# A change to a kernel

A Trainium2 kernel in raw Bass. Each change is traced through the code before it is run; then its result is given, and at the end why.

## The inputs

From the reference program:

~~~python
kernel_name = 'mk_conv_seq_d2_conv_nchw512_6e242d'
~~~

The reference program's inputs, by name, type and shape:

~~~text
x: float32 [2, 512, 48, 48]
L0_conv_gn_w: float32 [512]
L0_conv_gn_b: float32 [512]
L0_conv_qkv_w: float32 [1536, 512]
L0_conv_qkv_b: float32 [1536]
L0_conv_proj_w: float32 [512, 512]
L0_conv_proj_b: float32 [512]
L1_conv_Wq: float32 [576, 512]
L1_conv_Wk: float32 [576, 512]
L1_conv_Wv: float32 [512, 512]
L1_conv_Wout: float32 [512, 512]
L1_conv_bout: float32 [512]
~~~

## The kernel

This version passes the check below. Parts that the changes do not touch are left out, as marked.

~~~python
from contextlib import ExitStack
import concourse.bass as bass
from concourse import mybir
F32 = mybir.dt.float32
ALU = mybir.AluOpType
ACT = mybir.ActivationFunctionType
AX = mybir.AxisListType
P = 128
SIDE = 48
B, C, HW = 2, 512, SIDE * SIDE
T = B * HW
CT = C // P
D = 64
PAIRS = C // (2 * D)
GROUP = C // 32
CH = 384
NCH = T // CH
TT = CH // P
KT = HW // P
JB = HW // CH
KC = KT // 3
NB = B * PAIRS * JB
# ... lines 23 to 29 stand in the diff
PV_COPY_AT, DEN_TURN_AT, DEN_SPREAD_AT, STORE_AT = 4, 3, 4, 4
OUT_AHEAD = {(0, 2): (0,), (0, 3): (1,), (2, 2): (2,), (2, 3): (3,)}
JOIN_BEHIND = 4
def is_block(t, *numbers):
    return isinstance(t, int) and t in numbers
def sb_(ctx, nc, name, shape, dt=F32):
    return ctx.enter_context(nc.sbuf_tensor(name, shape, dt))
def norm_buffers(ctx, nc, psum, x_sb, par, gmat):
    N = B * CT
    gn = {"x": x_sb, "par": par, "gmat": gmat, "mean": psum[:, 6, 0:N], "pvar": psum[:, 7, 0:N],
          "stats": sb_(ctx, nc, "gn_stats", [P, N, JB, 6]), "mv": sb_(ctx, nc, "gn_mv", [P, N, 2])}
    for name in ("dif", "var", "sd", "rstd", "tmp", "scale", "shift"):
        gn[name] = sb_(ctx, nc, f"gn_{name}", [P, N])
    for name in ("parts_done", "tiles_done", "mean_mm", "dev_done", "var_mm", "var_done", "root_done", "step"):
        gn[name + "_sem"] = ctx.enter_context(nc.semaphore(name))
    gn["x_in"] = [[ctx.enter_context(nc.semaphore(f"x_in{n}_{h}")) for h in range(XH)] for n in range(N)]
    return gn
def norm_part(nc, dve, gn, n, j):
    b, c = divmod(n, CT)
    if j % (JB // XH) == 0:
        dve.wait_ge(gn["x_in"][n][j * XH // JB], 16)
# ... lines 51 to 56 left out
def norm_mean(nc, pe, gn, b):
    s = slice(b * CT, (b + 1) * CT)
# ... lines 59 to 61 left out
def norm_variance(nc, pe, gn, b):
    s = slice(b * CT, (b + 1) * CT)
# ... lines 64 to 66 left out
def norm_root(nc, act, gn, b):
    s = slice(b * CT, (b + 1) * CT)
    act.wait_ge(gn["var_done_sem"], b + 1)
    nc.scalar.activation(gn["sd"][:, s], gn["var"][:, s], ACT.Sqrt).then_inc(gn["root_done_sem"], 1)
def norm_scale(nc, dve, gn, b):
    s = slice(b * CT, (b + 1) * CT)
# ... lines 73 to 83 left out
    in_turn(nc.vector.tensor_tensor(tmp, dif, dif, ALU.mult))
    nc.vector.tensor_tensor(var, tmp, gn["mv"][:, s, 1], ALU.add).then_inc(gn["dev_done_sem"], 1)
    dve.wait_ge(gn["var_mm_sem"], b + 1)
    nc.vector.tensor_scalar(var, pvar, GN_EPS, None, ALU.add).then_inc(gn["var_done_sem"], 1)
    dve.wait_ge(gn["root_done_sem"], b + 1)
    dve.wait_ge(gn["var_done_sem"], b + 1)
    in_turn(nc.vector.reciprocal(rs, sd))
    in_turn(nc.vector.tensor_tensor(tmp, rs, rs, ALU.mult))
    in_turn(nc.vector.tensor_tensor(tmp, tmp, var, ALU.mult))
    in_turn(nc.vector.tensor_scalar(tmp, tmp, -0.5, 1.5, ALU.mult, ALU.add))
    in_turn(nc.vector.tensor_tensor(rs, rs, tmp, ALU.mult))
    in_turn(nc.vector.tensor_tensor(scale, rs, gn["par"]["gn_w"], ALU.mult))
    in_turn(nc.vector.tensor_tensor(tmp, scale, mean, ALU.mult))
    in_turn(nc.vector.tensor_tensor(shift, gn["par"]["gn_b"], tmp, ALU.subtract))
    assert done[0] == (b + 1) * NORM_STEPS
def first_norm_stage(nc, gn, x_d, small, weights, w_in):
    with ExitStack() as ctx:
# ... lines 101 to 103 left out
        def _(sp):
            def load_x(n):
                b, c = divmod(n, CT)
                for h in range(XH):
                    tokens = slice(b * HW + h * HW // XH, b * HW + (h + 1) * HW // XH)
# ... lines 109 to 133 left out
def out_projection(nc, bank, w, att):
    for c in range(CT):
        mm = nc.tensor.matmul(bank, w[c], att[:, c, :], start=(c == 0), stop=(c == CT - 1))
    return mm
def qkv_stage(nc, name, psum, bufs, weights, w_in, qkv, first, stored, norm=None, out_proj=None):
    with ExitStack() as ctx:
        def sem(n):
            return ctx.enter_context(nc.semaphore(f"{name}_{n}"))
        xc, att, res, qk, vo = bufs["xc"], bufs["att"], bufs["res"], bufs["qk"], bufs["vo"]
        emb, bias, bv = qkv["emb"], qkv["bias"], qkv["bv"]
        if out_proj:
            att_in = [out_proj["early"]["att_in"], out_proj["early"]["att_in1"]]
            res_in = [out_proj["early"]["res_in"], sem("res_in1")]
        xc_ready = sem("xc_ready")
        out_mm = sem("out_mm")
        qk_mm = sem("qk_mm")
        v_mm = sem("v_mm")
        qk_out = sem("qk_out")
        qk_read = sem("qk_read") if emb else qk_out
        v_done = sem("v_done")
        q_stored, k_stored, v_stored, x_stored = stored["q"], stored["k"], stored["v"], stored["x"]
        emb_mm, emb_copied = sem("emb_mm"), sem("emb_copied")
        block = ctx.enter_context(nc.Block())
        MT = 2 * CT
        def qk_bank(m):
            return psum[:, m % 4, 0:CH]
        def v_bank(p, tt):
            return psum[:, 4 + (TT * p + tt) % 2, 0:C]
        def out_bank(m):
            return psum[:, 6 + m % 2, 0:CH]
# ... lines 164 to 172 left out
        def emb_rows(i, m):
            return bufs["emb_parts"][:, m, bass.ds(i % JB * (CH // SIDE), CH // SIDE)].unsqueeze(2)\
                .broadcast_to([P, CH // SIDE, SIDE])
        def emb_cols(m):
            return bufs["emb_parts"][:, m, SIDE:2 * SIDE].unsqueeze(1).broadcast_to([P, CH // SIDE, SIDE])
        @block.sync
        def _(sp):
# ... lines 180 to 185 left out
            def load_first():
                sp.wait_ge(q_stored, 16 * JB)
                sp.wait_ge(k_stored, 16 * JB)
                for p in range(2):
                    sp.dma_start(first["qst"][p][:, :], qkv["qk"][0, :, p * CH:(p + 1) * CH])\
                        .then_inc(first["q_in"][p], 16)
                for c in range(KC):
                    sp.dma_start(first["kst"][:, c * CH:(c + 1) * CH], qkv["qk"][CT, :, c * CH:(c + 1) * CH])\
                        .then_inc(first["k_in"][c], 16)
# ... lines 195 to 198 left out
            def pair(it, last):
                for p in range(2):
# ... lines 201 to 212 left out
                    for half, stored in ((0, q_stored), (1, k_stored)):
                        sp.wait_ge(qk_out, MT * i + CT * (half + 1))
                        sp.dma_start(qkv["qk"].rearrange("m p t -> p m t")[:, half * CT:(half + 1) * CT, tokens(i)],
                                     qk[half][:, :, :]).then_inc(stored, 16)
# ... lines 217 to 221 left out
        def _(pe):
# ... lines 223 to 234 left out
            if emb:
                pe.wait_ge(w_in[emb["w_at"]], 16)
                pe.wait_ge(w_in[emb["x_at"]], 16)
                for m in range(MT):
                    mm = nc.tensor.matmul(psum[:, 4 + m // 4, (m % 4) * P:(m % 4) * P + 2 * SIDE],
                                          emb["w"][:, m * P:(m + 1) * P], emb["x"][:, :], start=True, stop=True)
                mm.then_inc(emb_mm, 1)
            def pair(it, last):
                for p in range(2):
                    i = 2 * it + p
                    pe.wait_ge(xc_ready, CT * (i + 1))
                    for m in range(MT):
# ... lines 247 to 252 left out
                        for c in range(CT):
                            mm = nc.tensor.matmul(qk_bank(m), qkv["w"][:, c, m * P:(m + 1) * P], xc[p][:, c, :],
                                                  start=(c == 0), stop=(c == CT - 1))
                        mm.then_inc(qk_mm, 1)
# ... lines 257 to 264 left out
                    for tt in range(TT):
# ... lines 266 to 269 left out
                        for c in range(CT):
                            mm = nc.tensor.matmul(v_bank(p, tt), xc[p][:, c, tt * P:(tt + 1) * P], qkv["wv"][:, c, :],
                                                  start=(c == 0), stop=(c == CT - 1))
                        mm.then_inc(v_mm, 1)
# ... lines 274 to 277 left out
        def _(act):
            if emb:
                act.wait_ge(emb_mm, 1)
                nc.scalar.activation(bufs["emb_parts"][:, :, :].rearrange("p (a m) t -> p a m t", a=2),
                                     psum[:, 4:6, :].rearrange("p a (m t) -> p a m t", m=4)[:, :, :, 0:2 * SIDE],
                                     ACT.Copy).then_inc(emb_copied, 1)
            def pair(it, last):
                for p in range(2):
                    i = 2 * it + p
                    for m in range(MT):
                        half, mt = divmod(m, CT)
                        if mt == 0 and not is_block(i, 0):
# ... lines 290 to 293 left out
                    if norm and is_block(i, 1):
                        norm_root(nc, act, norm, 1)
# ... lines 296 to 298 left out
        def _(dve):
            def input_chunk(i, p):
                if out_proj:
                    dve.wait_ge(res_in[p], 16 * (i // 2 + 1))
                if not is_block(i, 0, 1):
# ... lines 304 to 306 left out
                for c in range(CT):
                    if out_proj:
                        if is_block(i, 0):
# ... lines 310 to 312 left out
                        d = nc.vector.scalar_tensor_tensor(out=xc[p][:, c, :],
                                                           in0=psum[:, c, 0:CH] if is_block(i, 0) else out_bank(c),
                                                           scalar=out_proj["bias"][:, c:c + 1], in1=res[p][:, c, :],
                                                           op0=ALU.add, op1=ALU.add)
                    else:
                        n = bass.ds(i // JB * CT + c, 1)
                        d = nc.vector.tensor_scalar(xc[p][:, c, :], norm["x"][:, c, tokens(i)], norm["scale"][:, n],
                                                    norm["shift"][:, n], ALU.mult, ALU.add)
                    d.then_inc(xc_ready, 1)
            def add_cols(i, m):
                half, mt = divmod(m, CT)
                dve.wait_ge(qk_read, MT * i + m + 1)
                nc.vector.tensor_tensor(image(qk[half][:, mt, :]), image(qk[half][:, mt, :]), emb_cols(m), ALU.add)\
# ... lines 326 to 329 left out
            def pair(it, last):
                for p in range(2):
                    i = 2 * it + p
                    for m in range(MT):
                        half, mt = divmod(m, CT)
                        if emb:
                            if mt == 0 and not is_block(i, 0):
                                dve.wait_ge((q_stored, k_stored)[half], 16 * i)
                            dve.wait_ge(qk_mm, MT * i + m + 1)
                            nc.vector.tensor_tensor(image(qk[half][:, mt, :]), image(qk_bank(m)), emb_rows(i, m),
                                                    ALU.add).then_inc(qk_read, 1)
# ... lines 341 to 344 left out
                        if norm and is_block(i, 1):
                            for k in range(m * CT * JB // MT, (m + 1) * CT * JB // MT):
                                norm_part(nc, dve, norm, CT + k // JB, k % JB)
                    if norm and is_block(i, 1):
                        norm_tiles(nc, dve, norm, 1)
                    if not (last and p == 1):
                        input_chunk(i + 1, 1 - p)
                    if norm and is_block(i, 1):
                        norm_scale(nc, dve, norm, 1)
                    for tt in range(TT):
                        if tt == 0 and not is_block(i, 0, 1):
                            dve.wait_ge(v_stored[p], 16 * it)
                        dve.wait_ge(v_mm, TT * i + tt + 1)
                        if bv is not None and is_block(i, 0):
                            dve.wait_ge(w_in[qkv["bv_at"]], 16)
                        if bv is not None:
                            d = nc.vector.tensor_tensor(vo[p][:, tt, :], v_bank(p, tt), bv[:, :], ALU.add)
# ... lines 362 to 365 left out
def output_stage(nc, name, psum, bufs, early, bias, att_d, res_d, out_d):
    with ExitStack() as ctx:
        def sem(n):
            return ctx.enter_context(nc.semaphore(f"{name}_{n}"))
        xc, att, res = bufs["xc"], bufs["att"], bufs["res"]
        w, w_in = early["w"], early["w_in"]
        att_in = [early["att_in"], early["att_in1"]]
        res_in = [early["res_in"], sem("res_in1")]
        out_mm, summed = sem("out_mm"), sem("summed")
        stored = [sem(f"stored{p}") for p in range(2)]
# ... lines 376 to 378 left out
        def bank(p, m):
            return psum[:, CT * p + m, 0:CH]
        @block.sync
        def _(sp):
            sp.dma_start(res[1][:, :, :], rows(res_d, 1)).then_inc(res_in[1], 16)
            with sp.Fori(0, NCH // 2 - 1) as it:
                for p in range(2):
                    i = 2 * it + p
                    sp.wait_ge(out_mm, CT * (i + 1))
                    sp.dma_start(att[p][:, :, :], rows(att_d, i + 2)).then_inc(att_in[p], 16)
# ... lines 389 to 391 left out
        def _(act):
            with act.Fori(0, NCH // 2) as it:
                for p in range(2):
                    act.wait_ge(summed, CT * (2 * it + p + 1))
                    act.dma_start(rows(out_d, 2 * it + p), xc[p][:, :, :]).then_inc(stored[p], 16)
            for p in range(2):
                act.wait_ge(stored[p], 16 * (NCH // 2))
        @block.tensor
        def _(pe):
            pe.wait_ge(w_in, 16)
            def pair(it):
                for p in range(2):
                    i = 2 * it + p
                    if is_block(i, 0):
# ... lines 406 to 409 left out
                    if not is_block(i, 0, 1):
# ... lines 411 to 418 left out
        def _(dve):
            def pair(it):
                for p in range(2):
                    i = 2 * it + p
                    dve.wait_ge(res_in[p], 16 * (it + 1))
                    if not is_block(i, 0, 1):
                        dve.wait_ge(stored[p], 16 * it)
                    for m in range(CT):
                        dve.wait_ge(out_mm, CT * i + m + 1)
                        nc.vector.scalar_tensor_tensor(out=xc[p][:, m, :], in0=bank(p, m), scalar=bias[:, m:m + 1],
                                                       in1=res[p][:, m, :], op0=ALU.add, op1=ALU.add)\
                            .then_inc(summed, 1)
# ... lines 431 to 443 stand in the diff
        v_in = [sem(f"v_in{c}") for c in range(KC)]
        scored = sem("scored")
        copied = sem("copied")
        maxed = sem("maxed")
        folded = sem("folded")
        turned = sem("turned")
        reduced = sem("reduced")
        broadcast = sem("broadcast")
        mx_ready = sem("mx_ready")
        dve_shifted, pool_shifted = sem("dve_shifted"), sem("pool_shifted")
        exp_done = sem("exp_done")
        paired = sem("paired")
        weighed, pv_done = sem("weighed"), sem("pv_done")
# ... lines 457 to 462 stand in the diff
        def slot(t, s):
            return KT * t + s + 1
        def scored_count(g):
            return 2 * KT + g
        def pv_count(t, c):
            return 2 * KC + KC * t + c + 1
        def maxed_count(t, s):
            return (KT - 2) * t + s - 1
        def group(t, c):
            return KC * t + c + 1
        def before(t, n):
            return isinstance(t, int) and t < n
        def live(t):
            return not isinstance(t, int) or 0 <= t < NB
        def last(t):
            return isinstance(t, int) and t == NB - 1
        def s_banks(k):
# ... lines 480 to 491 stand in the diff
        def shift_part(engine, par, c, q0, q1):
            x = prob[par][:, :, 3 * c:3 * c + 3, q0:q1]
            m = mx[par][:, :, q0:q1].unsqueeze(2).broadcast_to([P, 2, 3, q1 - q0])
            return engine.tensor_tensor(x, x, m, ALU.subtract)
        def blocks(engine, body):
            for t in range(4):
                body(t, t % 2)
            with engine.Fori(0, (NB - 4) // 2) as it:
                for p in range(2):
                    body(2 * it + 4 + p, p)
            for t in range(NB, NB + 3):
                body(t, t % 2)
        @block.sync
        def _(sp):
            sp.wait_ge(stored_before["v"][0], 16 * (NCH // 2))
            sp.wait_ge(stored_before["v"][1], 16 * (NCH // 2))
            sp.wait_ge(stored_before["q"], 16 * NCH)
            sp.wait_ge(stored_before["k"], 16 * NCH)
            def loads(b, hp):
                pair = b * PAIRS + hp
                for j in range(JB):
                    t = pair * JB + j
                    if not before(t, 2):
                        sp.wait_ge(scored, scored_count(slot(t - 2, KT - 1)))
                        sp.dma_start(
                            qst[j % 2][:, :],
                            qk_d[bass.ds(hp, 1), :, bass.ds(b * HW + j * CH, CH)].rearrange("m p t -> p (m t)"))\
                            .then_inc(q_in[j % 2], 16)
                    if j == 0 and not before(t, 1):
                        for c in range(KC):
                            sp.wait_ge(scored, scored_count(slot(t - 1, 3 * c + 2)))
                            sp.dma_start(
                                kst[:, c * CH:(c + 1) * CH],
                                qk_d[bass.ds(PAIRS + hp, 1), :, bass.ds(b * HW + c * CH, CH)]
                                .rearrange("m p t -> p (m t)")).then_inc(k_in[c], 16)
                    if j == 1:
                        for c in range(KC):
                            sp.wait_ge(pv_done, pv_count(t - 2, c))
                            sp.dma_start(
                                vst[:, 3 * c:3 * c + 3, :],
                                v_d[bass.ds(b * HW + c * CH, CH), bass.ds(hp * P, P)]
# ... lines 533 to 537 left out
            for p in range(2):
                sp.wait_ge(stored[p], 16 * (NB // (2 * B)))
            for dst, src, signal in next_loads:
                sp.dma_start(dst, src).then_inc(signal, 16)
        @block.tensor
        def _(pe):
            pe.sem_inc(scored, 2 * KT)
            pe.sem_inc(pv_done, 2 * KC)
            def bank_free(t, c, k):
                if c > 0 or not before(t, 1):
                    pe.wait_ge(copied, slot(t, 3 * (c - 1) + k) if live(t) else slot(NB - 1, KT - 1))
                if c == BROADCAST_AT + 1 and not before(t, 1) and live(t - 1):
                    pe.wait_ge(mx_ready, 3 * (t - 1) + k + 1)
# ... lines 551 to 560 stand in the diff
                    for r in range(3):
                        mm = nc.tensor.transpose(psum[:, 2 * r + e, CH:512], fold[:, e, r * P:(r + 1) * P], ident)
                mm.then_inc(turned, 1)
            def broadcast_max(t, c):
                for r in range(3):
                    bank_free(t + 1, c, r)
                    pe.wait_ge(reduced, 3 * t + r + 1)
                    for e in range(2):
                        mm = nc.tensor.transpose(psum[:, 2 * r + e, CH:512],
                                                 mcol[:, e, r:r + 1].broadcast_to([P, P]), ident)
                mm.then_inc(broadcast, 1)
# ... lines 572 to 583 stand in the diff
                    pe.wait_ge(q_in[par], 16 * (t // 2 + 1))
                if k == 0:
                    pe.wait_ge(k_in[c], 16 * (t // JB + 1))
                for e in range(2):
                    rows = slice(e * D, (e + 1) * D)
                    mm = nc.tensor.matmul(psum[:, 2 * k + e, 0:CH], kst[rows, (3 * c + k) * P:(3 * c + k + 1) * P],
                                          qst[par][rows, :], start=True, stop=True, tile_position=(e * D, 0))
                mm.then_inc(scored, 1)
            def weigh(t, par, c):
                if c == 0 and not before(t, 1):
                    pe.wait_ge(pv_copied, t)
                pe.wait_ge(v_in[c], 16 * (t // JB + 1))
                pe.wait_ge(exp_done, 2 * group(t, c))
                for kt in range(3 * c, 3 * c + 3):
                    for d in range(0, P, 32):
                        mm = nc.tensor.matmul(psum[d:d + 32, 6, 0:CH], vst[:, kt, d:d + 32],
                                              prob[par][:, d // D, kt, :], start=(kt == 0), stop=(kt == KT - 1),
                                              tile_position=(0, d))
                if c == KC - 1:
                    mm.then_inc(weighed, 1)
            def add_keys(t, par, c):
                if c == 0 and not before(t, 1):
                    pe.wait_ge(den_copied, t)
# ... lines 607 to 611 left out
                for n, tiles in enumerate(rounds):
                    for i, tile in enumerate(tiles):
                        r = i * P // len(tiles)
                        mm = nc.tensor.matmul(psum[r:r + 32, 7, 0:CH], ones[:, :], tile, start=(c == 0 and n == 0),
                                              stop=(c == KC - 1 and (n == len(rounds) - 1 or r % D > 0)), tile_position=(0, r))
                mm.then_inc(pv_done, 1)
            def first_out_tiles(tiles):
                pe.wait_ge(ahead["w_in"], 16)
                pe.wait_ge(ahead["att_in"], 16)
                for m in tiles:
                    w = [ahead["w"][:, c, m * P:(m + 1) * P] for c in range(CT)]
                    out_projection(nc, psum[:, m, 0:CH], w, ahead["att"]).then_inc(ahead["out_mm"], 1)
            def body(t, par):
                for c in range(KC):
# ... lines 626 to 636 stand in the diff
                            bank_free(t, c, k)
                            scores(t, par, c, k)
                    if c == TURN_AT and not before(t, 1) and live(t - 1):
                        bank_free(t, c, 2)
                        turn(t - 1)
                    tv, pv, cv = behind(t, par, c, PV_LAG)
                    if live(tv):
                        weigh(tv, pv, cv)
                    if not live(t) and (t - NB, c) in OUT_AHEAD:
                        bank_free(t, c, 2)
                        first_out_tiles(OUT_AHEAD[t - NB, c])
                    if live(tv):
# ... lines 649 to 651 left out
        def _(act):
            def copy(t, par, s):
                c, k = divmod(s, 3)
                if s < 3:
                    act.wait_ge(scored, scored_count(slot(t, s)))
                else:
                    act.wait_ge(maxed, maxed_count(t, s))
                if c == TURN_AT and not before(t, 1):
                    act.wait_ge(reduced, 3 * (t - 1) + k + 1)
                if not before(t, 2):
                    act.wait_ge(pv_done, pv_count(t - 2, c))
                nc.scalar.activation(prob[par][:, :, s, :], s_banks(k)[:, :, 0:CH], ACT.Copy).then_inc(copied, 1)
            def copy_max(t, par, r):
                if r == 0:
                    act.wait_ge(broadcast, t + 1)
                    if not before(t, 2):
                        act.wait_ge(dve_shifted, group(t - 2, KC - 1))
                        act.wait_ge(pool_shifted, group(t - 2, KC - 1))
                nc.scalar.activation(mx[par][:, :, r * P:(r + 1) * P], s_banks(r)[:, :, CH:512], ACT.Copy)\
                    .then_inc(mx_ready, 1)
            def exponential(t, par, c, e):
                act.wait_ge(dve_shifted, group(t, c))
                if not last(t):
# ... lines 675 to 708 stand in the diff
                        if c == BROADCAST_AT and not before(t, 1) and live(t - 1):
                            copy_max(t - 1, 1 - par, k)
                    for e in range(2):
# ... lines 712 to 722 stand in the diff
            act.wait_ge(stored_before["k"], 16 * NCH)
            if stored_before["x"]:
                act.wait_ge(stored_before["x"][0], 16 * (NCH // 2))
                act.wait_ge(stored_before["x"][1], 16 * (NCH // 2))
            blocks(act, body)
            for p in range(2):
                act.wait_ge(stored[p], 16 * (NB // 2))
        @block.gpsimd
        def _(pool):
            def body(t, par):
                for c in range(KC):
                    if c == 0:
                        pool.wait_ge(mx_ready, 3 * (t + 1))
                    pool.wait_ge(copied, slot(t, 3 * c + 2))
                    pool.wait_ge(dve_shifted, group(t, c))
                    if c == JOIN_BEHIND and live(t + 2):
                        pool.wait_ge(maxed, maxed_count(t + 2, 2))
                    shift_part(nc.gpsimd, par, c, SHIFT_DVE[c], CH).then_inc(pool_shifted, 1)
            with pool.Fori(0, NB // 2 - 1) as it:
                for par in range(2):
                    body(2 * it + par, par)
            body(NB - 2, 0)
        @block.vector
        def _(dve):
            def reduce(t, r):
                dve.wait_ge(turned, t + 1)
                if not before(t, 1):
                    dve.wait_ge(broadcast, t)
                nc.vector.tensor_reduce(mcol[:, :, r], s_banks(r)[:, :, CH:512], AX.X, ALU.max).then_inc(reduced, 1)
            def maximum(t, par, s):
                r = run[s % 2]
                dve.wait_ge(scored, scored_count(slot(t, s)))
                if s == 3:
                    dve.wait_ge(copied, slot(t, 2))
# ... lines 757 to 761 left out
            def join_copies(t, par):
                dve.wait_ge(copied, slot(t, 1))
                if not before(t, 1):
# ... lines 765 to 767 left out
            def fold_slots(t):
                dve.wait_ge(maxed, maxed_count(t, KT - 1))
                if not before(t, 1):
                    dve.wait_ge(turned, t)
                nc.vector.tensor_tensor(fold[:, :, :], run[0][:, :, :], run[1][:, :, :], ALU.max).then_inc(folded, 1)
            def pair_tiles(t, par, c):
                dve.wait_ge(exp_done, 2 * group(t, c))
                if c >= 2 or not before(t, 1):
                    dve.wait_ge(pv_done, pv_count(t, c - 2))
                nc.vector.tensor_tensor(two_tiles[c % 2][:, :, :], prob[par][:, :, 3 * c, :],
                                        prob[par][:, :, 3 * c + 1, :], ALU.add).then_inc(paired, 1)
            def shift(t, par, c):
                if c == 0:
# ... lines 781 to 824 stand in the diff
                            maximum(t, par, 3 * c + k)
                    if c == KC - 1 and live(t):
                        fold_slots(t)
                    ts, ps, cs = behind(t, par, c, SHIFT_LAG)
                    if live(ts):
                        shift(ts, ps, cs)
            blocks(dve, body)
def program(nc, x, params, qkv_w, qkv_bv, proj_w, w1, w1v, w1e, wout, emb, consts, out):
    def dram(name, shape, dt=F32):
        return nc.dram_tensor(name, shape, dt, kind="Internal").ap()
    qk_d = dram("qk_scratch", (2 * CT, P, T))
# ... lines 836 to 841 stand in the diff
        par_sb = sb_(ctx, nc, "par_sb", [P, 2 * CT + 2 * CT + CT + CT])
        ones, gmat, ident = const_sb[:, 0:32], const_sb[:, 32:32 + P], const_sb[:, 32 + P:32 + 2 * P]
        par = {"gn_w": par_sb[:, 0:CT], "gn_b": par_sb[:, CT:2 * CT], "qkv_b": par_sb[:, 2 * CT:4 * CT],
               "proj_b": par_sb[:, 4 * CT:5 * CT], "bout": par_sb[:, 5 * CT:6 * CT]}
        kst = sb_(ctx, nc, "kst", [P, HW])
        qst = [sb_(ctx, nc, f"qst{i}", [P, CH]) for i in range(2)]
        first = [{"kst": kst, "qst": qst,
                  "k_in": [ctx.enter_context(nc.semaphore(f"k_in{c}_{layer}")) for c in range(KC)],
                  "q_in": [ctx.enter_context(nc.semaphore(f"q_in{p}_{layer}")) for p in range(2)]}
                 for layer in range(2)]
        stored = {stage: {"q": ctx.enter_context(nc.semaphore(f"q_stored_{stage}")),
                          "k": ctx.enter_context(nc.semaphore(f"k_stored_{stage}")),
                          "v": [ctx.enter_context(nc.semaphore(f"v_stored{p}_{stage}")) for p in range(2)],
                          "x": [ctx.enter_context(nc.semaphore(f"x_stored{p}_{stage}")) for p in range(2)]
# ... lines 856 to 858 left out
        def chunk_bufs(c2, stage, early, qkv):
            def two(name, shape):
                return [sb_(c2, nc, f"{name}{i}_{stage}", shape) for i in range(2)]
            def second(name):
                return sb_(c2, nc, f"{name}1_{stage}", [P, CT, CH])
            return {"xc": two("xc", [P, CT, CH]),
                    "att": [early["att"], early["att1"]] if early else None,
                    "res": [early["res"], second("resc")] if early else None,
                    "qk": two("qk", [P, CT, CH]) if qkv else None,
                    "vo": two("vo", [P, TT, C]) if qkv else None}
        def rows(d, i):
            return d.rearrange("(c p) t -> p c t", p=P)[:, :, i * CH:(i + 1) * CH]
        def early_loads(c1, stage, w, res_d):
            early = {"w": sb_(c1, nc, f"wo_{stage}", [P, CT, C]), "att": sb_(c1, nc, f"attc0_{stage}", [P, CT, CH]),
                     "att1": sb_(c1, nc, f"attc1_{stage}", [P, CT, CH]),
                     "res": sb_(c1, nc, f"resc0_{stage}", [P, CT, CH])}
            for signal in ("w_in", "att_in", "res_in", "out_mm", "att_in1"):
                early[signal] = c1.enter_context(nc.semaphore(f"{signal}_{stage}"))
            return early, [(early["w"][:, :, :], weights(w), early["w_in"]),
                           (early["att"][:, :, :], rows(att_d, 0), early["att_in"]),
                           (early["att1"][:, :, :], rows(att_d, 1), early["att_in1"]),
                           (early["res"][:, :, :], rows(res_d, 0), early["res_in"])]
        def attention(layer, next_loads, ahead, stored_before):
            with ExitStack() as c2:
                def two(name, shape, dt=F32):
                    return [sb_(c2, nc, f"{name}{i}_{layer}", shape, dt) for i in range(2)]
                bufs = {"vst": sb_(c2, nc, f"vst_{layer}", [P, KT, P]), "prob": two("prob", [P, 2, KT, CH]),
                        "run": two("run", [P, 2, CH]), "fold": sb_(c2, nc, f"fold_{layer}", [P, 2, CH]),
# ... lines 887 to 897 stand in the diff
            x_sb = sb_(c1, nc, "x_sb", [P, CT, T])
            wq = sb_(c1, nc, "wq0", [P, CT, 3 * C])
            bv = sb_(c1, nc, "bv0", [P, C])
            gn = norm_buffers(c1, nc, psum, x_sb, par, gmat)
            w = weights(qkv_w)
            w_in = semaphores(c1, "l0", 4)
            first_norm_stage(nc, gn, x, [(const_sb[:, :], consts), (par_sb[:, :], params)],
                             [(wq[:, :, 0:C], w[:, :, 0:C]), (wq[:, :, C:2 * C], w[:, :, C:2 * C]), (wq[:, :, 2 * C:3 * C], w[:, :, 2 * C:3 * C]),
                              (bv[:, :], qkv_bv.partition_broadcast(P))], w_in)
            qkv_stage(nc, "l0", psum, chunk_bufs(c1, "l0", None, True), [], w_in,
                      {"w": wq[:, :, 0:2 * C], "w_at": (0, 1), "wv": wq[:, :, 2 * C:3 * C], "wv_at": 2,
                       "bias": par["qkv_b"], "bv": bv, "bv_at": 3, "emb": None, "qk": qk_d, "v": v_d}, first[0], stored["l0"], norm=gn)
        with ExitStack() as c1:
            early, loads = early_loads(c1, "l1", proj_w, x)
            we = sb_(c1, nc, "we1", [P, 2 * C])
            em = sb_(c1, nc, "em1", [P, 2 * SIDE])
            we_in, em_in, wq_in, wk_in, wv_in = semaphores(c1, "l1", 5)
            attention(0, [(we[:, :], w1e, we_in), (em[:, :], emb, em_in)] + loads, early, stored["l0"])
            wq = sb_(c1, nc, "wq1", [P, CT, 2 * C])
            wv = sb_(c1, nc, "wv1", [P, CT, C])
            bufs = chunk_bufs(c1, "l1", early, True)
            bufs["emb_parts"] = sb_(c1, nc, "emb_parts", [P, 2 * CT, 2 * SIDE])
            qkv_stage(nc, "l1", psum, bufs,
# ... lines 921 to 923 left out
                      {"w": wq, "w_at": (3, 4), "wv": wv, "wv_at": 5, "bias": None, "bv": None,
                       "emb": {"w": we, "w_at": 0, "x": em, "x_at": 1}, "qk": qk_d, "v": v_d}, first[1], stored["l1"],
                      out_proj={"w": early["w"], "w_at": 2, "bias": par["proj_b"], "att": att_d, "res": x,
                                "dst": h_d, "early": early})
        with ExitStack() as c1:
            early, loads = early_loads(c1, "l2", wout, h_d)
            attention(1, loads, early, stored["l1"])
            output_stage(nc, "l2", psum, chunk_bufs(c1, "l2", early, False), early, par["bout"], att_d, h_d, out)
# ... lines 932 to 949 left out
def kernel(x, L0_conv_gn_w, L0_conv_gn_b, L0_conv_qkv_w, L0_conv_qkv_b, L0_conv_proj_w, L0_conv_proj_b,
# ... lines 951 to 956 left out
    qkv_w = np.asarray(L0_conv_qkv_w).reshape(8, D, 3, C).transpose(3, 2, 0, 1).reshape(C, 3 * C)
    qkv_b = np.asarray(L0_conv_qkv_b).reshape(8, D, 3).transpose(2, 0, 1).reshape(3 * C)
    wqk = np.concatenate([np.asarray(L1_conv_Wq), np.asarray(L1_conv_Wk)], 1)
    we = np.zeros((P, 2 * C), np.float32)
    we[0:D] = wqk[C:C + D]
# ... lines 962 to 981 left out
~~~

## The check

Each version is built for the chip and then run in the instruction-level simulator with its race detector on. The run must end, and the outputs must be finite and agree with the reference within bounds. A version can fail by a data race, a semaphore race, a deadlock, NaN or inf, wrong values, a read of memory that it has not written, or a refusal by the build. The simulator fills memory that was never written with NaN and refuses most reads of bytes that still belong to an earlier tile.

## Change 1, to the kernel above

~~~diff
--- before.py
+++ after.py
@@ -23,7 +23,7 @@
 SCALE = float(D) ** -0.5
 GN_EPS = 1e-5
 NORM_STEPS = 10
-XH = 2
+XH = 1
 SHIFT_DVE = [208, 208, 208, 304, 208, 208]
 SHIFT_LAG, EXP_LAG, PAIR_LAG, PV_LAG = 8, 9, 11, 11
 TURN_AT, BROADCAST_AT = 0, 1
@@ -431,13 +431,14 @@
             pair(0)
             with dve.Fori(1, NCH // 2) as it:
                 pair(it)
-def attention_stage(nc, name, psum, bufs, qk_d, v_d, att_d, next_loads, ahead, first, stored_before):
+def attention_stage(nc, name, psum, bufs, qk_d, v_d, att_d, next_loads, ahead, first, stored_before, den_d, inv_d):
     with ExitStack() as ctx:
         def sem(n):
             return ctx.enter_context(nc.semaphore(f"{name}_{n}"))
         kst, qst, vst, prob = first["kst"], first["qst"], bufs["vst"], bufs["prob"]
         run, fold, mx, mcol = bufs["run"], bufs["fold"], bufs["mx"], bufs["mcol"]
         den, dsum, dcol, dwide = bufs["den"], bufs["dsum"], bufs["dcol"], bufs["dwide"]
+        parts, inv = bufs["parts"], bufs["inv"]
         pvr, ob, two_tiles = bufs["pvr"], bufs["ob"], bufs["two_tiles"]
         ones, ident = bufs["ones"], bufs["ident"]
         q_in, k_in = first["q_in"], first["k_in"]
@@ -457,6 +458,8 @@
         den_copied, pv_copied = sem("den_copied"), sem("pv_copied")
         den_turned, den_summed, inverted = sem("den_turned"), sem("den_summed"), sem("inverted")
         widened, spread = sem("widened"), sem("spread")
+        den_stored, parts_in = sem("den_stored"), sem("parts_in")
+        inv_stored, inv_in = sem("inv_stored"), sem("inv_in")
         normed = sem("normed")
         stored = [sem(f"stored{p}") for p in range(2)]
         block = ctx.enter_context(nc.Block())
@@ -480,12 +483,10 @@
             return psum[:, 2 * k:2 * k + 2, :]
         pv_bank = psum[:, 6, 0:CH]
         den_bank = psum[:, 7, 0:CH]
-        def turned_den(t):
-            if live(t + 3):
-                return psum[:, 0:3, CH:512]
-            return psum[:, 4, 0:CH].rearrange("p (r x) -> p r x", r=3)
-        def spread_part(t, r):
-            return psum[:, r, CH:512] if live(t + 3) else psum[:, 5, r * P:(r + 1) * P]
+        def draining(t):
+            return isinstance(t, int) and t >= NB
+        def tail_count(t):
+            return t - (NB - 4)
         def behind(t, par, c, lag):
             d = (lag - c + KC - 1) // KC
             return t - d, (par + d) % 2, c - lag + d * KC
@@ -551,10 +552,10 @@
                 if c > BROADCAST_AT + 1 and not live(t) and live(t - 1):
                     pe.wait_ge(mx_ready, 3 * t)
             def spare_free(t, c):
-                if c == DEN_TURN_AT + 1 and not before(t, 3) and live(t - 3):
-                    pe.wait_ge(den_summed, 2 * (t - 2))
-                if c == DEN_SPREAD_AT + 1 and not before(t, 3) and live(t - 3):
-                    pe.wait_ge(normed, 3 * (t - 2))
+                if c == DEN_TURN_AT + 1 and draining(t):
+                    pe.wait_ge(den_summed, t - 2)
+                if c == DEN_SPREAD_AT + 1 and draining(t):
+                    pe.wait_ge(normed, t - 2)
             def turn(t):
                 pe.wait_ge(folded, t + 1)
                 for e in range(2):
@@ -572,12 +573,12 @@
             def turn_den(t):
                 pe.wait_ge(den_copied, t + 1)
                 for r in range(3):
-                    mm = nc.tensor.transpose(turned_den(t)[:, r, :], den[:, r * P:(r + 1) * P], ident)
+                    mm = nc.tensor.transpose(psum[:, 4, r * P:(r + 1) * P], den[:, r * P:(r + 1) * P], ident)
                 mm.then_inc(den_turned, 1)
             def spread_den(t):
-                pe.wait_ge(widened, t + 1)
+                pe.wait_ge(widened, tail_count(t))
                 for r in range(3):
-                    mm = nc.tensor.transpose(spread_part(t, r), dwide[:, r, :], ident)
+                    mm = nc.tensor.transpose(psum[:, 5, r * P:(r + 1) * P], dwide[:, r, :], ident)
                 mm.then_inc(spread, 1)
             def scores(t, par, c, k):
                 if c == 0 and k == 0:
@@ -626,11 +627,11 @@
                     spare_free(t, c)
                     if c == BROADCAST_AT and not before(t, 1) and live(t - 1):
                         broadcast_max(t - 1, c)
-                    if c == DEN_TURN_AT and not before(t, 3) and live(t - 3):
-                        bank_free(t, c, 1)
+                    if c == DEN_TURN_AT and draining(t):
+                        bank_free(t, c, 2)
                         turn_den(t - 3)
-                    if c == DEN_SPREAD_AT and not before(t, 3) and live(t - 3):
-                        bank_free(t, c, 1)
+                    if c == DEN_SPREAD_AT and draining(t):
+                        bank_free(t, c, 2)
                         spread_den(t - 3)
                     if live(t):
                         for k in range(3):
@@ -675,34 +676,60 @@
                     act.wait_ge(pool_shifted, group(t, c))
                 x = prob[par][:, e, 3 * c:3 * c + 3, :]
                 nc.scalar.activation(x, x, ACT.Exp, scale=SCALE).then_inc(exp_done, 1)
-            def copy_weighted(t):
+            def copy_weighted(t, par):
                 act.wait_ge(weighed, t + 1)
-                if not before(t, 1):
-                    act.wait_ge(normed, 3 * t)
-                nc.scalar.activation(pvr[:, :], pv_bank, ACT.Copy).then_inc(pv_copied, 1)
+                if not before(t, 2):
+                    act.wait_ge(normed, t - 1)
+                nc.scalar.activation(pvr[par][:, :], pv_bank, ACT.Copy).then_inc(pv_copied, 1)
             def copy_den(t):
                 act.wait_ge(pv_done, pv_count(t, KC - 1))
-                if not before(t, 1):
-                    act.wait_ge(den_turned, t)
+                if is_block(t, NB - 2, NB - 1):
+                    act.wait_ge(den_turned, tail_count(t - 1))
+                elif not before(t, 1):
+                    act.wait_ge(den_stored, 16 * t)
                 nc.scalar.activation(den[:, :], den_bank, ACT.Copy).then_inc(den_copied, 1)
             def widen(t):
                 act.wait_ge(inverted, t + 1)
-                if not before(t, 1):
-                    act.wait_ge(spread, t)
+                if t > NB - 3:
+                    act.wait_ge(spread, tail_count(t - 1))
                 nc.scalar.activation(dwide.rearrange("p r (e i) -> p r e i", e=2),
                                      dcol[:, :, :].unsqueeze(3).broadcast_to([P, 3, 2, D]), ACT.Copy)\
                     .then_inc(widened, 1)
+            def store_den(t, par):
+                act.wait_ge(den_copied, t + 1)
+                act.dma_start(den_d[par], den[0:P:32, :]).then_inc(den_stored, 16)
+            def load_parts(t, par):
+                act.wait_ge(den_stored, 16 * (t + 1))
+                if not before(t, 1):
+                    act.wait_ge(den_summed, t)
+                act.dma_start(parts[:, :], den_d[par].rearrange("x (r p) -> p (x r)", p=P),
+                              allow_slow_non_contiguous=True).then_inc(parts_in, 16)
+            def store_inverse(t, par):
+                act.wait_ge(inverted, t + 1)
+                act.dma_start(inv_d[par].rearrange("r e p -> p (r e)"), dcol[:, :, :].rearrange("p r e -> p (r e)"),
+                              allow_slow_non_contiguous=True).then_inc(inv_stored, 16)
+            def load_inverse(t, par):
+                act.wait_ge(inv_stored, 16 * (t + 1))
+                if not before(t, 1):
+                    act.wait_ge(normed, t)
+                for e in range(2):
+                    act.dma_start(inv[e * D:(e + 1) * D, :].rearrange("i (r p) -> i r p", p=P),
+                                  inv_d[par, :, e, :].partition_broadcast(D)).then_inc(inv_in, 16)
             def store(t, par):
                 pair = t // JB
                 pair_row, j_off = (pair % PAIRS) * P, (pair // PAIRS) * HW + (t % JB) * CH
-                act.wait_ge(normed, 3 * (t + 1))
+                act.wait_ge(normed, t + 1)
                 act.dma_start(att_d[bass.ds(pair_row, P), bass.ds(j_off, CH)], ob[par][:, :])\
                     .then_inc(stored[par], 16)
             def body(t, par):
                 for c in range(KC):
                     te, pe_, ce = behind(t, par, c, EXP_LAG)
+                    if c == 0 and live(t) and not before(t, 3):
+                        load_parts(t - 3, 1 - par)
+                    if c == 2 and not before(t, 4) and live(t - 1):
+                        load_inverse(t - 4, par)
                     for k in range(3):
-                        if k == 2 and c == DEN_TURN_AT and not before(t, 3) and live(t - 3):
+                        if k == 2 and c == DEN_TURN_AT and draining(t):
                             widen(t - 3)
                         if live(t):
                             copy(t, par, 3 * c + k)
@@ -712,11 +739,17 @@
                         if live(te):
                             exponential(te, pe_, ce, e)
                         if e == 0 and c == PV_COPY_AT and not before(t, 2) and live(t - 2):
-                            copy_weighted(t - 2)
+                            copy_weighted(t - 2, par)
                     if c == PV_COPY_AT and not before(t, 2) and live(t - 2):
                         copy_den(t - 2)
-                    if c == STORE_AT and not before(t, 3) and live(t - 3):
+                    if c == STORE_AT and not before(t, 4) and live(t - 1):
+                        store(t - 4, par)
+                    if c == STORE_AT and draining(t):
                         store(t - 3, 1 - par)
+                    if c == KC - 1 and live(t) and not before(t, 2):
+                        store_den(t - 2, par)
+                    if c == KC - 1 and live(t) and not before(t, 3):
+                        store_inverse(t - 3, 1 - par)
             act.wait_ge(stored_before["v"][0], 16 * (NCH // 2))
             act.wait_ge(stored_before["v"][1], 16 * (NCH // 2))
             act.wait_ge(stored_before["q"], 16 * NCH)
@@ -781,44 +814,60 @@
                     dve.wait_ge(mx_ready, 3 * (t + 1))
                 dve.wait_ge(copied, slot(t, 3 * c + 2))
                 shift_part(nc.vector, par, c, 0, CH if last(t) else SHIFT_DVE[c]).then_inc(dve_shifted, 1)
-            def sum_den(t, k):
-                parts = slice(0, 2) if k == 0 else slice(2, 3)
-                dve.wait_ge(den_turned, t + 1)
-                if live(t + 3):
-                    dve.wait_ge(scored, scored_count(slot(t + 3, 3 * DEN_TURN_AT + k)))
+            def sum_parts(t):
+                dve.wait_ge(parts_in, 16 * (t + 1))
                 if not before(t, 1):
                     dve.wait_ge(inverted, t)
-                groups = turned_den(t).rearrange("p r (e o i) -> p r e o i", e=2, o=2)[:, parts, :, :, 0]
-                nc.vector.tensor_reduce(dsum[:, parts, :], groups, AX.X, ALU.add).then_inc(den_summed, 1)
-            def invert(t):
-                dve.wait_ge(den_summed, 2 * (t + 1))
+                nc.vector.tensor_reduce(dsum[:, :, :], parts[:, :].rearrange("p (e o r) -> p r e o", e=2, o=2), AX.X,
+                                        ALU.add).then_inc(den_summed, 1)
+            def invert_parts(t):
+                dve.wait_ge(den_summed, t + 1)
                 if not before(t, 1):
-                    dve.wait_ge(widened, t)
+                    dve.wait_ge(inv_stored, 16 * t)
                 nc.vector.reciprocal(dcol[:, :, :], dsum[:, :, :]).then_inc(inverted, 1)
-            def norm(t, par, r):
-                q = slice(r * P, (r + 1) * P)
-                dve.wait_ge(spread, t + 1)
-                if live(t + 3):
-                    dve.wait_ge(scored, scored_count(slot(t + 3, 3 * DEN_SPREAD_AT + r // 2)))
+            def norm_loaded(t, par):
+                dve.wait_ge(inv_in, 32 * (t + 1))
                 dve.wait_ge(pv_copied, t + 1)
                 if not before(t, 2):
                     dve.wait_ge(stored[par], 16 * (t // 2))
-                nc.vector.tensor_tensor(ob[par][:, q], spread_part(t, r), pvr[:, q], ALU.mult).then_inc(normed, 1)
+                nc.vector.tensor_tensor(ob[par][:, :], inv[:, :], pvr[par][:, :], ALU.mult).then_inc(normed, 1)
+            def sum_turned(t):
+                dve.wait_ge(den_turned, tail_count(t))
+                dve.wait_ge(inverted, t)
+                turned_den = psum[:, 4, 0:CH].rearrange("p (r e o i) -> p r e o i", r=3, e=2, o=2)
+                nc.vector.tensor_reduce(dsum[:, :, :], turned_den[:, :, :, :, 0], AX.X, ALU.add).then_inc(den_summed, 1)
+            def invert_turned(t):
+                dve.wait_ge(den_summed, t + 1)
+                if t == NB - 3:
+                    dve.wait_ge(inv_stored, 16 * t)
+                else:
+                    dve.wait_ge(widened, tail_count(t - 1))
+                nc.vector.reciprocal(dcol[:, :, :], dsum[:, :, :]).then_inc(inverted, 1)
+            def norm_spread(t, par):
+                dve.wait_ge(spread, tail_count(t))
+                dve.wait_ge(pv_copied, t + 1)
+                dve.wait_ge(stored[par], 16 * (t // 2))
+                nc.vector.tensor_tensor(ob[par][:, :], psum[:, 5, 0:CH], pvr[par][:, :], ALU.mult).then_inc(normed, 1)
             def body(t, par):
                 for c in range(KC):
                     tp, pp, cp = behind(t, par, c, PAIR_LAG)
                     if live(tp) and not last(tp):
                         pair_tiles(tp, pp, cp)
+                    if c == 3 and not before(t, 4) and live(t - 1):
+                        norm_loaded(t - 4, par)
+                    if c == DEN_TURN_AT and draining(t):
+                        sum_turned(t - 3)
+                        invert_turned(t - 3)
+                    if c == DEN_SPREAD_AT and draining(t):
+                        norm_spread(t - 3, 1 - par)
                     for k in range(3):
+                        if c == 4 and live(t) and not before(t, 3):
+                            if k == 1:
+                                sum_parts(t - 3)
+                            if k == 2:
+                                invert_parts(t - 3)
                         if c == TURN_AT and not before(t, 1) and live(t - 1):
                             reduce(t - 1, k)
-                        if c == DEN_TURN_AT and k < 2 and not before(t, 3) and live(t - 3):
-                            sum_den(t - 3, k)
-                            if k == 1:
-                                invert(t - 3)
-                        if c == DEN_SPREAD_AT and k < 2 and not before(t, 3) and live(t - 3):
-                            for r in ((0, 1), (2,))[k]:
-                                norm(t - 3, 1 - par, r)
                         if c == 1 and k == 0 and live(t):
                             join_copies(t, par)
                         if c > 0 and live(t):
@@ -836,6 +885,8 @@
     v_d = dram("v_scratch", (T, C))
     att_d = dram("att_scratch", (C, T))
     h_d = dram("h_scratch", (C, T))
+    den_d = dram("den_scratch", (2, 4, CH))
+    inv_d = dram("inv_scratch", (2, 3, 2, P))
     with ExitStack() as ctx:
         psum = ctx.enter_context(nc.psum_tensor("psum", [P, 8, 512], F32))
         const_sb = sb_(ctx, nc, "const_sb", [P, 32 + 2 * P])
@@ -887,11 +938,12 @@
                         "mx": two("mx", [P, 2, CH]), "mcol": sb_(c2, nc, f"mcol_{layer}", [P, 2, 3]),
                         "den": sb_(c2, nc, f"den_{layer}", [P, CH]), "dsum": sb_(c2, nc, f"dsum_{layer}", [P, 3, 2]),
                         "dcol": sb_(c2, nc, f"dcol_{layer}", [P, 3, 2]),
-                        "dwide": sb_(c2, nc, f"dwide_{layer}", [P, 3, P]), "pvr": sb_(c2, nc, f"pvr_{layer}", [P, CH]),
+                        "dwide": sb_(c2, nc, f"dwide_{layer}", [P, 3, P]), "pvr": two("pvr", [P, CH]),
+                        "parts": sb_(c2, nc, f"parts_{layer}", [P, 12]), "inv": sb_(c2, nc, f"inv_{layer}", [P, CH]),
                         "ob": two("ob", [P, CH]), "two_tiles": two("two_tiles", [P, 2, CH]),
                         "ones": ones, "ident": ident}
                 attention_stage(nc, f"att{layer}", psum, bufs, qk_d, v_d, att_d, next_loads, ahead,
-                                first[layer], stored_before)
+                                first[layer], stored_before, den_d, inv_d)
         def semaphores(c1, stage, n):
             return [c1.enter_context(nc.semaphore(f"w_in{i}_{stage}")) for i in range(n)]
         with ExitStack() as c1:
~~~

### Trace

1. Constants: HW=2304, JB=6, KT=18, KC=6, NB=48, tail_count(t)=t−44. The hunks:
- `XH` 2→1: one x load and one `x_in` semaphore per n.
- `attention_stage` gains `den_d`, `inv_d`, `parts`, `inv`.
- New semaphores `den_stored`, `parts_in`, `inv_stored`, `inv_in`.
- `turned_den` and `spread_part` give way to `draining` and `tail_count`.
- `spare_free` acts only for t≥48, with new counts.
- `turn_den` writes bank 4, `spread_den` bank 5.
- The PE body calls both only when draining.
- ACT: `pvr[par]`, new waits in `copy_den` and `widen`, four DMA helpers, `normed` counts one per block.
- ACT body: new call sites.
- DVE: `sum_parts`, `invert_parts`, `norm_loaded` and three tail versions.
- DRAM `den_d` (2,4,384), `inv_d` (2,3,2,128).
- SBUF: second `pvr`, `parts` [128,12], `inv` [128,384].

2. `XH=1`: `j % 6 == 0` waits on `x_in[n][0] >= 16`, and `tokens` spans all 2304. The wait covers j=0..5.

3. Space in layer 0, bytes per partition: prob 110592, vst 9216, run 6144, fold 3072, mx 6144, den 1536, dwide 1536, pvr 3072, inv 1536, ob 3072, two_tiles 6144, kst 9216, qst 3072, constants 1248, early 26624, we and em 4480. The sum is 196704 plus about 120 of small tiles, some 16 KB under 208 KiB.

4. Ranges, with the loop covering bodies 4..47.
- `store_den(t-2)`: bodies 2..47, blocks 0..45.
- `load_parts`, `sum_parts`, `invert_parts`, `store_inverse` (t−3): bodies 3..47, blocks 0..44.
- `load_inverse`, `norm_loaded`, `store(t-4)`: bodies 4..48, blocks 0..44.
- Tail path: bodies 48..50, blocks 45..47.
Every block is normed and stored once. Block 45 is stored to `den_d[1]` although no `load_parts(45)` exists. Step 9 follows this.

5. Layouts and operands. `den[0:P:32, :]` is rows 0, 32, 64, 96, stepping partitions in dim 0 only; shape [4,384] matches `den_d[par]`. The pattern `"x (r p) -> p (x r)"` has x stride 384 and r stride 128 with count 3, giving 12 columns. `(e o r)` splits x into e and o, and the reduce over o fills `dsum[p,r,e]`. `inv_d` "p (r e)" receives `dcol`. `inv[e*64:(e+1)*64]` gets `inv_d[par,:,e,:]` on 64 partitions; the Trainium skill, "DMA: Bandwidth & Descriptors", allows a repeating source. No DMA touches PSUM or casts. The element-wise DMAs have 1536 and 768 descriptors in all, far under the limit. `norm_spread` has one PSUM input.

6. Steady state, block 10.
- `copy_den(10)`, body 12 c=4, waits `den_stored >= 160`, so `store_den(9)` has finished reading `den`.
- `store_den(10)`, c=5, waits `den_copied >= 11`. It overwrites `den_d[0]`, last read by `load_parts(8)`. At c=0 `load_parts(9)` waited `den_summed >= 9`, which follows `parts_in >= 144`.
- `load_parts(10)`, body 13, waits `den_stored >= 176` and `den_summed >= 10`.
- `sum_parts(10)` waits `parts_in >= 176` and `inverted >= 10`; `invert_parts(10)` waits `den_summed >= 11` and `inv_stored >= 160`.
- `store_inverse(10)`, body 13 c=5, waits `inverted >= 11`. `inv_d[0]` was last read by `load_inverse(8)`; `load_inverse(9)` at c=2 waited `normed >= 9`.
- `load_inverse(10)`, body 14, waits `inv_stored >= 176` and `normed >= 10`; `norm_loaded(10)` waits `inv_in >= 352`, `pv_copied >= 11`, `stored[0] >= 80`.
- `copy_weighted(12)` rewrites `pvr[0]` after `normed >= 11`.
Block 0 writes `den_d[0]`, `parts`, `inv_d[0]` and `inv` before each first read, by the same chain.

7. Can different increments meet a wait? Each of `den_stored`, `parts_in`, `inv_stored` has one DMA in flight, since the next issue sits behind a wait on the full count. `inv_in` has two, waited only at multiples of 32, and the next pair is held by `normed`. These counts are unambiguous.

8. Is there a cycle? ACT at c=4 of body t needs `norm_loaded(t-4)`, DVE c=3. That needs ACT's c=2 load, `pv_copied` from body t-2, and before it `pair_tiles(t-2, 4)`, whose exponential ACT issues at c=1. ACT at c=5 needs `inverted` from DVE c=4, k=2, which needs only earlier ACT work.
Tail, body 48: `turn_den(45)` waits `den_copied >= 46` (body 47), `copied` at the last slot and `mx_ready >= 144`, so banks 4 and 5 have no reader left. `sum_turned(45)` waits `den_turned >= 1`; `invert_turned(45)` waits `inv_stored >= 720`, met by `store_inverse(44)`. Then `widened`=1, `spread`=1, `norm_spread(45)` with `stored[1] >= 352` (22 odd blocks 1..43). `spare_free` waits `den_summed >= 46` at c=4 and `normed >= 46` at c=5, before body 49 rewrites banks 4 and 5. `invert_turned(46)` waits `widened >= 1` and `widen(46)` waits `spread >= 1`. All counts are reached.

9. Who guards `den` at the change from DRAM path to tail? Body 47, c=5: `act.dma_start(den_d[par], den[0:P:32, :]).then_inc(den_stored, 16)` for block 45 brings the count to 736. Body 48, c=4: `copy_den(46)` writes `den[:, :]`. There `is_block(t, NB - 2, NB - 1)` is true, so it runs `act.wait_ge(den_turned, tail_count(t - 1))` and the `elif` with `den_stored` is skipped. The other waits on `den_stored` are `load_parts(44)` at 720 and `copy_den(45)` at 720. No printed line waits for 736. `den_turned >= 1` orders only the PE read of `den`.

10. Does an indirect chain close it? `store_inverse(44)` is issued after `store_den(45)` on the same queue, and ACT waits `inv_stored >= 720` in `load_inverse(44)` before `copy_den(46)`. That is another DMA's semaphore. The Trainium skill, "DMA: Bandwidth & Descriptors", states that completion is not FIFO per issuing engine, that the semaphore write is strongly ordered only within one SDMA engine, and that a shared queue does not replace a wait on the DMA's own semaphore. On the chip the later 16-engine DMA may in practice cover the earlier one's engines, but no semaphore edge exists from the `store_den(45)` read to the write. The same unwaited DMA also leaves `den` to later allocations and `den_d[1]` to layer 1; the closing waits name `stored[p]` only.

11. Weighing. Space, layouts, counts and the tail's PSUM banks close, and values would be right because block 45's stored copy is never read. The one open item is the DMA read of `den` rows 0, 32, 64, 96 by `store_den(45)` against the ScalarE write in `copy_den(46)`, present on every schedule at body 48 of layer 0's attention. The forecast is a data race there. A pass needs the detector to order DMAs of one queue; a refusal of one of the new access patterns is a smaller possibility.

Verdict before the run: it fails with a data race (chance of passing: 27 in 100).

### Result

The version failed with a semaphore race.

~~~text
SemaphoreRace: The program ends on core 0 but no engine of the core is ordered after these semaphore increments. Wait for each on core 0 before the program ends (a plain Pool drain also waits for Pool's own DMAs):
  semaphore $192 att0_den_stored: Activation (I-3706) (incremented it to 736)
  semaphore $241 att1_den_stored: Activation (I-8615) (incremented it to 736)
~~~

## Trying a fix

Step 9 already found this fault: `store_den(45)` raises `den_stored` to 736 and nothing waits for that count. The message names it in both layers, `att0_den_stored` ($192, I-3706) and `att1_den_stored` ($241, I-8615). `copy_den(46)` must wait for 736 before it overwrites `den`.

~~~diff
--- before.py
+++ after.py
@@ -686,4 +686,6 @@
                 if is_block(t, NB - 2, NB - 1):
                     act.wait_ge(den_turned, tail_count(t - 1))
+                    if t == NB - 2:
+                        act.wait_ge(den_stored, 16 * t)
                 elif not before(t, 1):
                     act.wait_ge(den_stored, 16 * t)
~~~

For t = 46 the wait is 16 * 46 = 736, exactly the last increment, and its DMA was issued one body earlier, so no deadlock arises. Block 47 must skip it, since 752 is never reached. The wait orders ScalarE after the read of `den` and the write of `den_d[1]` in both layers. `parts_in`, `inv_stored` and `inv_in` already have final waits. The remaining risk is a second fault behind the reported one, in a left-out line or in wrong values. Chance of passing: 88 in 100.

The patched version passed the check.

The run confirms that a wait for 736 in `copy_den(46)` clears the message in both layers; the patched version was not run on a chip. The patch adds the missing wait on the semaphore that the message names. The cause's "must wait for 736 before it overwrites `den`" is too strong: the message asks for a wait before the program ends. No other printed place needs mending.

## Why change 1 failed

The deciding rule comes from the message: some engine of the core must be ordered after each DMA's semaphore increment before the program ends. Before the change `den` was read by TensorE alone, in `turn_den`, and `den_turned` ordered each rewrite, so no DMA increment on it could stay open.

On a chip the fault is likely harmless (not run). The Trainium skill, "DMA: Bandwidth & Descriptors", states that a completion increment lands after every earlier write of its SDMA engine, that a 128-partition tile uses all 16 engines, and that an earlier descriptor of a queue has finished reading once a later one completes. The later `store` DMAs are waited in full, so by that rule they cover the data of `store_den(45)` and the +1s that its SDMA engines post, not the part of the increment that the issuing sequencer adds. Here the message asks for a wait on `den_stored` itself.

The trace in hindsight. Step 9 found the fact, "No printed line waits for 736", but step 11 classed it as a data race on `den`, "present on every schedule". Step 7 checked only that waits are unambiguous: "the next issue sits behind a wait on the full count". After block 45 there is no next issue, and 736 against 720 showed an increment left open at the end.

Step 10 took the missing semaphore edge as proof of a race. It left out the rule on earlier reads in the same queue. Under that rule `inv_stored >= 720` in `load_inverse(44)` likely covers the read of `store_den(45)`, provided `store_inverse(44)` uses all 16 engines. Step 10 also held that the DMA leaves `den` to later allocations and `den_d[1]` to layer 1. That fails in the same way, because the later `store` DMAs of the same queue are waited in full. The patched version has the wait before `copy_den(46)`, so its pass does not tell whether that place needed one or a wait at the end would do. The ranges, the counts and the sum of 196704 bytes recount correctly.

To carry over. When a change adds a DMA semaphore and the last blocks switch to another path, compare the semaphore's final count with the highest wait on it. A last DMA whose result nobody reads can still need a wait (for Pool's own DMAs a plain Pool drain serves too) before the program ends for this check to pass.
